# A change to a kernel

A Trainium2 kernel in raw Bass. Each change is traced through the code before it is run; then its result is given, and at the end why.

## The inputs

From the reference program:

~~~python
kernel_name = 'mk_gps_d1_gnn_r32_9541a4'
~~~

The reference program's inputs, by name, type and shape:

~~~text
x: float32 [3125, 256]
src: int32 [50000]
dst: int32 [50000]
edge_weight: float32 [50000]
L0_gnn_eps: float32 [1]
L0_gnn_w1: float32 [256, 256]
L0_gnn_b1: float32 [256]
L0_gnn_w2: float32 [256, 256]
L0_gnn_b2: float32 [256]
L0_mix_Wq: float32 [256, 256]
L0_mix_Wk: float32 [256, 256]
L0_mix_Wv: float32 [256, 256]
L0_mix_Wm: float32 [256, 256]
L0_mix_W1: float32 [512, 512]
L0_mix_W2: float32 [512, 256]
L0_mix_g1: float32 [256]
L0_mix_b1: float32 [256]
L0_mix_g2: float32 [256]
L0_mix_b2: float32 [256]
L0_ffn_gate_w: float32 [256, 8]
L0_ffn_gate_b: float32 [8]
L0_ffn_W1: float32 [8, 256, 512]
L0_ffn_b1: float32 [8, 512]
L0_ffn_W2: float32 [8, 512, 256]
L0_ffn_b2: float32 [8, 256]
~~~

## The kernel

This version passes the check below. Parts that the changes do not touch are left out, as marked.

~~~python
from contextlib import ExitStack
import concourse.bass as bass
from concourse import mybir
F32 = mybir.dt.float32
I32 = mybir.dt.int32
F32R = mybir.dt.float32r
ALU = mybir.AluOpType
ACT = mybir.ActivationFunctionType
AX = mybir.AxisListType
P = 128
WIN = 64
WIDE = 400
LN_EPS = 1e-5
ATT_EPS = 1e-6
class Steps:
    def __init__(self, sem):
        self.sem, self.before, self.here, self.loop = sem, 0, 0, 0
    def enter(self, i, per):
        self.before, self.here, self.loop, self.per = self.before + self.here, 0, i * per, per
    def leave(self, n):
        assert self.here == self.per, (self.here, self.per)
        self.before, self.here, self.loop = self.before + n * self.per, 0, 0
    def mark(self, ins):
        ins.then_inc(self.sem, 1)
        self.here += 1
        return self.loop + (self.before + self.here)
def graph_layer(nc, a, out):
    N, D = a["x"].shape
    E = a["src"].shape[0]
    NT = -(-N // P)
    NP = NT * P
    LAST = N - (NT - 1) * P
    KH = D // P
    EG = 4 * P
    CH = EG // P
    GROUPS = -(-E // EG)
    FULL = (GROUPS - 2) // 16 * 16
    NCH = GROUPS * CH
    NB = 5
    STAGES = 5
    RING, HOTS, WINS = 32, 4, 3
    STEP_GROUPS = [2, 2, 2, 2] + [3 if n % 2 == 0 else 2 for n in range(NT - 5)] + [3, 3, 3, 3, 3]
    assert KH == 2 and E % 16 == 0 and FULL == GROUPS - 2 and sum(STEP_GROUPS) + NT == GROUPS
    H1 = a["L0_mix_W1"].shape[1]
    NE, _, HE = a["L0_ffn_W1"].shape
    HC = HE // P
    HEADS = 8
    DH = D // HEADS
    PAIRS = 2 * N
    XT_TILES = (PAIRS + NE * (P - 1)) // P
    XT_TILES += XT_TILES % 2
    ctx = ExitStack()
    sb = lambda n, s, d=F32: ctx.enter_context(nc.sbuf_tensor(n, s, d))
    sem = lambda n: ctx.enter_context(nc.semaphore(n))
    bank = [ctx.enter_context(nc.psum_tensor(f"bank{i}", [P, 512], F32)) for i in range(8)]
    ds = bass.ds
    xn_rows = nc.dram_tensor("xn_rows", [NP, D], F32, kind="Internal").ap()
    xn2_rows = nc.dram_tensor("xn2_rows", [NP, D], F32, kind="Internal").ap()
    results = nc.dram_tensor("expert_results", [2 * NP + XT_TILES * P, D], F32, kind="Internal").ap()
    SIZES = dict(mix_w=KH * 5 * D + 2 * KH * H1 + H1 // P * D + KH * D, spare=8 * D, xT=KH * NP, aggT=KH * NP, e_w1=KH * NE * HE, q_w2=NE * HC * D)
    with ExitStack() as whole:
        flat = {n: whole.enter_context(nc.sbuf_tensor(n, [P, size], F32)) for n, size in SIZES.items()}
# ... lines 63 to 65 left out
    def weight(k, n):
        placed[0] += k * n
        return mix_w[:, placed[0] - k * n:placed[0]].rearrange("p (k n) -> p k n", k=k)
# ... lines 69 to 88 left out
    eb2 = e_b2[:, :]
    halves = lambda t: t.rearrange("p (h n) -> p h n", h=KH)
# ... lines 91 to 95 left out
    c_loc = sb("c_loc", [P, NCH]); c_w = sb("c_w", [P, NCH]); c_dst = sb("c_dst", [P, NCH]); c_src = sb("c_src", [P, NCH], I32)
    base = sb("base", [1, -(-GROUPS // 8) * 8], I32)
    READY = 6
    SHORT = 2 * CH - READY
    far = sb("far", [1, 4]); flag = sb("flag", [1, 1], I32); idx = sb("idx", [P, 1], I32)
    order = sb("order", [1, -(-(GROUPS + SHORT) // CH) * CH]); ahead = sb("ahead", [1, GROUPS]); sorted_ = sb("sorted", [P, 1]); shift2 = sb("shift2", [P, NT])
    onehot = spare[:, 0:HOTS * CH * WIN].rearrange("p (b j n) -> p b j n", b=HOTS, j=CH)
    stats = sb("stats", [P, NT, 6]); mv = sb("mv", [P, NT, 2])
    std = sb("std", [P, NT]); rstd = sb("rstd", [P, NT])
    std2 = sb("std2", [P, NT, 2]); inv2 = sb("inv2", [P, NT, 2])
    kqe = [eb2[:, b * 2 * D:(b + 1) * 2 * D] for b in range(2)]
    k_t = [eb2[:, (4 + b) * D:(5 + b) * D] for b in range(2)]
    tail = q_w2[:, KH * NP:NE * HC * D]
    x_t = [tail[:, b * (D + 1):(b + 1) * (D + 1)] for b in range(3)]
    kx = eb2[:, D:3 * D]
    xn2 = lambda t: x_t[t % 3][:, 0:D]
    xn2T = [eb2[:, (1 + b) * D:(2 + b) * D] for b in range(2)]
    hT = spare[:, 4 * D:6 * D].rearrange("p (h n) -> p h n", n=P)
    z2, z1 = spare[:, 6 * D:7 * D], spare[:, 7 * D:8 * D]
    kxT = spare[:, 4 * D:6 * D]; kvT = halves(z2)
    kvm = tail[:, 3 * (D + 1):3 * (D + 1) + KH * D].rearrange("p (m n) -> p m n", m=KH)
    ks_bd = halves(tail[:, 3 * (D + 1) + KH * D:3 * (D + 1) + (KH + 1) * D])
    mT, den, mzT = halves(eb2[:, 6 * D:7 * D]), eb2[:, 7 * D:8 * D], halves(eb2[:, 0:D])
    def mlp_bank(t):
        return bank[7] if t < 5 else bank[1] if t == NT - 1 else bank[6]
    def g1T(t):
        return halves(eb2[:, 6 * D:7 * D] if t < 5 else eb2[:, 4 * D:5 * D] if t == NT - 1 else eb2[:, 3 * D:4 * D])
    logits = sb("logits", [P, NT, NE])
    ks = sb("ks", [P, KH]); b2sum = sb("b2sum", [P, D])
    st2 = sb("st2", [P, 2, 6]); mv2 = sb("mv2", [P, 2, 2]); sd2 = sb("sd2", [P, 2]); rs2 = sb("rs2", [P, 2])
    S = {n: sem(n) for n in (
        "first_loaded", "rest_loaded", "edges_loaded", "pads", "w_cleared", "consts", "masks", "dve", "src_cast", "edge_rows", "edge_cols", "src_ready", "cols_ready", "flag_ready",
        "ln_var", "ln_std", "ln_shift", "xs_last", "mlp_loaded", "sp_past", "xs_ready", "xs_T", "xT_done", "xn_stored", "eps_ready", "agg_set",
        "kv_steps", "kv_sums", "pe_kq", "kq_min", "kq_exp", "kq_ready", "kx_acc", "den_sum", "den_ready",
        "onehots", "win_ready", "win_added", "x_summed", "pool_past", "dve_past", "act_past", "pe_past",
        "mT_ready", "m_ready", "mv_ready", "sd_ready", "z1_ready", "zT_ready",
        "mzT_ready", "h_ready", "hT_ready", "m2_ready", "mv2_ready", "sd2_ready", "m2_free", "agg_ready",
        "sorted_sum", "sorted_ready", "g1_ready", "g1T_ready", "g2_ready", "g2_done", "row_done")}
    gath_done = [sem(f"gath_done{s}") for s in range(RING // CH)]
    dve_steps = Steps(S["dve"])
    def dve_link(eng, ins):
        eng.wait_ge(S["dve"], dve_steps.mark(ins))
    def load_values(engine, cells, most, why):
        _, values = nc.values_load_multi_w_load_instructions(cells, engines=[engine], min_val=0, max_val=most, skip_runtime_bounds_check_because=why)
        return values
    rows = lambda w: w.rearrange("(c p) n -> p c n", p=P)
    cols = lambda v: v.rearrange("(c p) -> p c", p=P)
    spread = lambda v: v.partition_broadcast(P)
    CHUNKS = NT // NB
    T_BANKS = (bank[0], bank[1], bank[7])
# ... lines 146 to 148 left out
    def sp_prologue(sp):
# ... lines 150 to 158 left out
        for c in (*range(CHUNKS - 2), CHUNKS - 1, CHUNKS - 2):
            sp.wait_ge(S["xs_last" if c == CHUNKS - 1 else "xs_ready"], NB if c == CHUNKS - 1 else (c + 1) * NB)
            sp.dma_start(xn_rows[c * NB * P:(c + 1) * NB * P, :].rearrange("(j p) d -> p j d", p=P), xs[:, c * NB:(c + 1) * NB, :]).then_inc(S["xn_stored"], 16)
    def pool_prologue(pool):
# ... lines 163 to 187 left out
    def act_prologue(act):
        LAST_ROW = E - EG
        for n, (t, v) in enumerate(((r_int[:, 0, :], a["dst"]), (r_int[:, 1, :], a["src"]), (r_w, a["edge_weight"]))):
            act.dma_start(t[0:FULL, :], v[0:FULL * EG].rearrange("(g e) -> g e", e=EG)).then_inc(S["edges_loaded"], 16)
        act.wait_ge(S["w_cleared"], 1)
        for n, (t, v) in enumerate(((r_int[:, 0, :], a["dst"]), (r_int[:, 1, :], a["src"]), (r_w, a["edge_weight"]))):
            act.dma_start(t[FULL:FULL + 1, :], v[FULL * EG:(FULL + 1) * EG].rearrange("(g e) -> g e", e=EG)).then_inc(S["edges_loaded"], 16)
            skip = (FULL + 1) * EG - LAST_ROW if n == 2 else 0
            act.dma_start(t[FULL + 1:FULL + 2, skip:EG], v[LAST_ROW + skip:E].rearrange("(g e) -> g e", g=1)).then_inc(S["edges_loaded"], 16)
        act.wait_ge(S["consts"], 1)
        act.activation(sd2[:, 0:1], epsln[:, :], ACT.Sqrt, bias=epsln[:, 0:1])
        def root(c):
            act.wait_ge(S["ln_var"], c + 1)
            act.activation(std[:, c * NB:(c + 1) * NB], mv[:, c * NB:(c + 1) * NB, 1], ACT.Sqrt, bias=epsln[:, 0:1]).then_inc(S["ln_std"], 1)
        def normalise(c):
            act.wait_ge(S["ln_shift"], c + 1)
            for t in tiles_of(c):
                act.activation(xs[:, t, :], xres[:, t, :], ACT.Identity, scale=rstd[:, t:t + 1], bias=shift2[:, t:t + 1]).then_inc(S["xs_ready"], 1)
        def turn(c):
            for t in tiles_of(c):
                act.wait_ge(S["xs_T"], t + 1)
                act.activation(xT[:, :, t * P:(t + 1) * P], halves(T_BANKS[t % 3][:, 0:D]), ACT.Copy).then_inc(S["xT_done"], 1)
        def keep_columns(n, t):
            act.wait_ge(S["edge_cols"], n + 2)
            act.activation(t[:, :].rearrange("p (g j) -> p j g", j=CH), bank[3 + n][:, 0:NCH].rearrange("p (j g) -> p j g", j=CH), ACT.Copy).then_inc(S["cols_ready"], 1)
        root(0)
        act.wait_ge(S["edges_loaded"], 144)
        act.activation(r_src[0:GROUPS, :], r_int[0:GROUPS, 1, :], ACT.Copy).then_inc(S["src_cast"], 1)
        for c in range(CHUNKS - 1):
            root(c + 1)
# ... lines 218 to 224 left out
    def set_sums(dve, c):
        nodes = slice(c * NB * P, (c + 1) * NB * P)
        dve.wait_ge(S["xT_done"], (c + 1) * NB)
        dve.tensor_scalar(aggT[:, :, nodes], xT[:, :, nodes], eps1[:, 0:1], None, ALU.mult).then_inc(S["agg_set"], 1)
    def dve_prologue(dve):
        def moments_of(c):
            dve.wait_ge(x_loaded[c], 32 if c == CHUNKS - 1 else 16)
            for t in tiles_of(c):
                ins = dve.bn_stats(stats[:, t, :], xres[:, t, :])
            dve_link(dve, ins)
            for t in tiles_of(c):
                ins = dve.bn_aggr(mv[:, t, :], stats[:, t, :])
            ins.then_inc(S["ln_var"], 1)
        def shift_of(c):
            tiles_ = slice(c * NB, (c + 1) * NB)
            dve.wait_ge(S["ln_std"], c + 1)
            dve_link(dve, dve.reciprocal(rstd[:, tiles_], std[:, tiles_]))
            dve.scalar_tensor_tensor(out=shift2[:, tiles_], in0=mv[:, tiles_, 0], scalar=-1.0, in1=rstd[:, tiles_], op0=ALU.mult, op1=ALU.mult).then_inc(S["ln_shift"], 1)
        dve.memset(r_w[FULL:FULL + 2, :], 0.0).then_inc(S["w_cleared"], 1)
        moments_of(0)
        for c in range(1, CHUNKS):
# ... lines 246 to 277 left out
    def pe_prologue(pe):
        def turn(c):
            for t in tiles_of(c):
                if t < (CHUNKS - 1) * NB:
                    pe.wait_ge(S["xs_ready"], t + 1)
                else:
                    pe.wait_ge(S["xs_last"], t - (CHUNKS - 1) * NB + 1)
                if t >= 3:
                    pe.wait_ge(S["xT_done"], t - 2)
                for h in range(KH):
                    ins = pe.transpose(T_BANKS[t % 3][:, h * P:(h + 1) * P], xs[:, t, h * P:(h + 1) * P], ident[:, :])
                ins.then_inc(S["xs_T"], 1)
        corner = ident[0:GROUPS, 0:GROUPS]
        def edge_turn(n, t):
            for j in range(CH):
                ins = pe.transpose(bank[2 + n][:, j * GROUPS:(j + 1) * GROUPS], t[0:GROUPS, j * P:(j + 1) * P], corner)
            ins.then_inc(S["edge_cols"], 1)
        pe.wait_ge(S["masks"], 1)
        pe.wait_ge(S["src_cast"], 1)
        edge_turn(0, r_src)
        for c in range(CHUNKS):
            if c == CHUNKS - 2:
# ... lines 300 to 302 left out
                for n in range(2):
                    ins = pe.matmul(bank[6][0:1, n * P:n * P + GROUPS], r_stat[0:GROUPS, n:n + 1], corner, start=True, stop=True)
                ins.then_inc(S["edge_cols"], 1)
            turn(c)
    ps_kq, ps_kx = [bank[0], bank[1]], [bank[2], bank[5]]
    ps_kxT, ps_kvT, ps_kvm = bank[6], bank[7], bank[1]
    ps_m, ps_hid, ps_m2 = bank[1], bank[5], bank[7]
    ps_nd, ps_zT = bank[0][:, 0:D], bank[0][:, D:2 * D]
    STEPS2 = NT + STAGES - 1
    FIRST_GROUP = [NT + sum(STEP_GROUPS[:i]) for i in range(STEPS2)]
    def full_at(t):
        last = t * CH + READY + 2
        by_group = next((i for i in range(STEPS2) if last < FIRST_GROUP[i] + STEP_GROUPS[i]), STEPS2)
        return max(t + STAGES - 1, by_group)
    full = [[t for t in range(NT) if full_at(t) == i] for i in range(STEPS2 + 1)]
    turned = [[]] + full[:STEPS2 - 1]
    TAIL = full[STEPS2 - 1] + full[STEPS2]
    turned_by = lambda i: sum(len(v) for v in turned[:i])
    assert all(len(v) <= 1 for v in turned) and len(TAIL) <= 3 and not any(turned[:STAGES])
    ps_n = lambda t: (ps_m2, ps_hid, bank[0])[TAIL.index(t)] if t in TAIL else ps_m2
    def win(g):
        return ([bank[3], bank[4], bank[6]] if g < NT else [bank[3], bank[4], bank[2]])[g % WINS]
    def sp_graph(sp):
        rest = ((g_w1[:, :, :], rows(a["L0_gnn_w1"])), (g_w2[:, :, :], rows(a["L0_gnn_w2"])), (g_b1[:, :], cols(a["L0_gnn_b1"])),
                (w_kv[:, :, D:2 * D], rows(a["L0_mix_Wv"])), (w_m[:, :, :], rows(a["L0_mix_Wm"])), (m_g1[:, :], cols(a["L0_mix_g1"])), (m_b1[:, :], cols(a["L0_mix_b1"])),
                (w_1[:, :, :], rows(a["L0_mix_W1"])), (w_2[:, :, :], rows(a["L0_mix_W2"])), (row_g2[:, :], spread(a["L0_mix_g2"])),
                (gate_w[:, :, :], rows(a["L0_ffn_gate_w"])), (gate_b[:, :], spread(a["L0_ffn_gate_b"])))
        sp.wait_ge(S["xn_stored"], 16 * CHUNKS)
        for t in range(NT):
            b = t % 3
            if t >= 3:
                sp.wait_ge(S["kx_acc"], t - 2)
                sp.wait_ge(S["x_summed"], t - 2)
            sp.dma_start(x_t[b][:, 0:D], xn_rows[t * P:(t + 1) * P, :]).then_inc(x_got[b], 16)
            if 2 <= t < 2 + len(rest):
                w, v = rest[t - 2]
                sp.dma_start(w, v, allow_slow_non_contiguous=True).then_inc(S["mlp_loaded" if t < 5 else "rest_loaded"], 16)
    MLP, REST = 16 * 3, 16 * 9
    def pool_graph(pool):
        pool.wait_ge(S["src_ready"], 1)
        pool.wait_ge(S["xn_stored"], 16 * CHUNKS)
        for c in range(NCH):
            if c < NT:
                pool.wait_ge(S["xs_T"], c + 1)
            if c >= RING and c % CH == 0:
                pool.wait_ge(S["win_ready"], (c - RING) // CH + 1)
            pool.indirect_dma_start(out=ring[c % RING], out_offset=None, in_=xn_rows[:, :],
                                    in_offset=bass.IndirectOffsetOnAxis(ap=c_src[:, c:c + 1], axis=0)).then_inc(gath_done[c // CH % (RING // CH)], 16)
    def pe_group(pe, g):
        if g >= WINS:
            pe.wait_ge(S["win_added"], g - WINS + 1)
        pe.wait_ge(S["onehots"], g + 1)
        for j in range(CH):
            c = g * CH + j
            s = c % RING
            if j == 0:
                pe.wait_ge(gath_done[s // CH], 16 * CH * (c // RING + 1))
            for m in range(KH):
                ins = pe.matmul(win(g)[:, m * WIN:(m + 1) * WIN], ring[s][:, m * P:(m + 1) * P], onehot[:, g % HOTS, j, :],
                                start=(j == 0 and m == 0), stop=(j == CH - 1), skip_group_check=True)
        ins.then_inc(S["win_ready"], 1)
        if g >= READY and (g - READY) % CH == 0:
            pe_g1(pe, (g - READY) // CH)
        if g > READY and (g - READY) % CH == 1:
            pe_g2(pe, (g - READY) // CH)
    def pe_g1(pe, t):
        if t == 0:
            pe.wait_ge(S["mlp_loaded"], MLP)
            pe.wait_ge(S["sorted_ready"], 1)
        pe.wait_ge(S["win_added"], min(t * CH + READY, GROUPS))
        if 0 < t < NT - 1:
            pe.wait_ge(S["g2_done"], t)
        if t == 5:
            pe.wait_ge(S["kv_steps"], 3)
        for m in range(KH):
            for k in range(KH):
                ins = pe.matmul(mlp_bank(t)[:, m * P:(m + 1) * P], g_w1[:, k, m * P:(m + 1) * P], aggT[:, k, t * P:(t + 1) * P], start=(k == 0), stop=(k == KH - 1))
        ins.then_inc(S["g1_ready"], 1)
    def pe_g2(pe, t):
        pe.wait_ge(S["g1T_ready"], t + 1)
        for k in range(KH):
            ins = pe.matmul(mlp_bank(t)[:, D:2 * D], g1T(t)[:, k, :], g_w2[:, k, :], start=(k == 0), stop=(k == KH - 1))
        ins.then_inc(S["g2_ready"], 1)
    def pe_graph(pe):
        def sum_kx(t):
            n = P if t < NT - 1 else LAST
            pe.wait_ge(x_got[t % 3], 16 * (t // 3 + 1))
            pe.wait_ge(S["kq_ready"], t + 1)
            for m in range(KH):
                ins = pe.matmul(ps_kx[m][:, 0:D + 1], k_t[t % 2][0:n, m * P:(m + 1) * P], x_t[t % 3][0:n, :], start=(t == 0), stop=(t == NT - 1), skip_group_check=True)
            ins.then_inc(S["kx_acc"], 1)
        pe.wait_ge(S["first_loaded"], 16 * 5)
        pe.wait_ge(S["xT_done"], NT)
        for t in range(NT):
# ... lines 397 to 403 left out
                    ins = pe.matmul(kq[:, D + m * P:D + (m + 1) * P], w_q[:, k, m * P:(m + 1) * P], xT[:, k, t * P:(t + 1) * P], start=(k == 0), stop=(k == KH - 1))
            ins.then_inc(S["pe_kq"], 1)
            if t == 0:
                pe.wait_ge(S["flag_ready"], 1)
                pe.matmul(bank[7][:, 0:1], ones[0:1, :], far[0:1, 1:2], start=True, stop=True).then_inc(S["sorted_sum"], 1)
                pe.wait_ge(S["cols_ready"], 3)
                pe.wait_ge(S["src_ready"], 1)
            if t > 0:
                sum_kx(t - 1)
                pe_group(pe, t - 1)
        sum_kx(NT - 1)
        pe_group(pe, NT - 1)
        def transpose_kx():
            pe.wait_ge(S["kv_steps"], 1)
            pe.wait_ge(S["win_added"], NT - 1)
            for m in range(KH):
                for c in range(KH):
                    ins = pe.transpose(ps_kxT[:, m * D + c * P:m * D + (c + 1) * P], kx[:, m * D + c * P:m * D + (c + 1) * P], ident[:, :])
            ins.then_inc(S["kv_sums"], 1)
        def times_wv():
            pe.wait_ge(S["rest_loaded"], REST)
            pe.wait_ge(S["kv_steps"], 3)
            pe.wait_ge(S["g2_done"], 5)
            for m in range(KH):
                for c in range(KH):
                    ins = pe.matmul(ps_kvT[:, m * P:(m + 1) * P], w_kv[:, c, D + m * P:D + (m + 1) * P], kxT[:, m * D + c * P:m * D + (c + 1) * P],
                                    start=(c == 0), stop=(c == KH - 1))
            ins.then_inc(S["kv_sums"], 1)
        def times_wm():
            pe.wait_ge(S["kv_steps"], 4)
            for m in range(KH):
                ins = pe.matmul(ps_kvm[:, m * D:(m + 1) * D], kvT[:, m, :], w_m[:, m, :], start=True, stop=True)
            ins.then_inc(S["kv_sums"], 1)
        def turn(t):
            pe.wait_ge(S["n2_ready"], t + 1)
            for h in range(KH):
                ins = pe.transpose(ps_n(t)[:, D + h * P:D + (h + 1) * P], xn2(t)[:, h * P:(h + 1) * P], ident[:, :])
            ins.then_inc(S["n2_T"], 1)
        def score(t):
            pe.wait_ge(S["n2T_ready"], t + 1)
            for k in range(KH):
                ins = pe.matmul(ps_n(t)[:, 0:NE], xn2T[t % 2][:, k * P:(k + 1) * P], gate_w[:, k, :], start=(k == 0), stop=(k == KH - 1))
            ins.then_inc(S["logit_ready"], 1)
        for i in range(STEPS2):
            here = range(FIRST_GROUP[i], FIRST_GROUP[i] + STEP_GROUPS[i])
            if i >= 4:
                pe.wait_ge(S["hT_ready"], i - 3)
# ... lines 451 to 467 left out
            for t in turned[i]:
                pe.wait_ge(S["m2_free"], i - 2)
                turn(t)
            for g in here[1:2]:
                pe_group(pe, g)
            for t in turned[i]:
                score(t)
# ... lines 475 to 481 left out
                times_wv()
            if 1 <= i < NT + 1:
                pe.wait_ge(S["mT_ready"], i)
                if i == 1:
                    pe.wait_ge(S["kv_steps"], 5)
                for k in range(KH):
                    ins = pe.matmul(ps_m[:, 0:D], mT[:, k, :], kvm[:, k, :], start=(k == 0), stop=(k == KH - 1))
                ins.then_inc(S["m_ready"], 1)
            if i == 0:
                times_wm()
                pe.wait_ge(S["kv_steps"], 2)
            for g in here[2:]:
                pe_group(pe, g)
            if i < NT:
                if i >= 2:
                    pe.wait_ge(S["mzT_ready"], i - 1)
                for m in range(KH):
                    ins = pe.matmul(ps_nd[:, m * P:(m + 1) * P], ks_bd[:, m, :], qT[:, m, i * P:(i + 1) * P], start=True, stop=True)
                ins.then_inc(S["den_sum"], 1)
        pe_g1(pe, NT - 2)
        pe_g1(pe, NT - 1)
# ... lines 503 to 516 left out
    def dve_graph(dve):
        first_of = {}
        def build(g):
            at = lambda v: v[:, g * CH:(g + 1) * CH].unsqueeze(2).to_broadcast([P, CH, WIN])
            hot = onehot[:, g % HOTS, :, :]
            dve_link(dve, dve.tensor_tensor(hot, at(c_loc), iota_w[:, 0:WIN].unsqueeze(1).to_broadcast([P, CH, WIN]), ALU.is_equal))
            dve.tensor_tensor(hot, hot, at(c_w), ALU.mult).then_inc(S["onehots"], 1)
        def add(g):
            if g % 8 == 0:
                n = min(8, GROUPS - g)
                for k, v in enumerate(load_values(mybir.EngineType.DVE, base[0:1, g:g + n], N, "a group's first node is a dst")):
                    first_of[g + k] = v
            dve.wait_ge(S["win_ready"], g + 1)
            if g >= READY and (g - READY) % CH == 0:
                dve.wait_ge(S["g1_ready"], (g - READY) // CH + 1)
            if g > 0:
                dve.wait_ge(S["win_added"], g)
            v = aggT[:, :, ds(first_of[g], WIN)]
            dve.tensor_tensor(v, v, win(g)[:, 0:KH * WIN].rearrange("p (h n) -> p h n", h=KH), ALU.add).then_inc(S["win_added"], 1)
            if g + HOTS < GROUPS:
                build(g + HOTS)
            if g > READY and (g - READY) % CH == 2:
                add_g2((g - READY) // CH)
        row = lambda t: xres[:, t, :]
        terms = [0] * NT
        def arrived(t, done, count):
            terms[t] += 1
            if terms[t] == 2:
                dve.wait_ge(S[done], count)
                dve_link(dve, dve.bn_stats(stats[:, t, :], row(t)))
                dve.bn_aggr(mv[:, t, :], stats[:, t, :]).then_inc(S["var_ready"], 1)
        def settle(t):
            dve.wait_ge(S["std_ready"], TAIL[0] + t + 1)
            dve_link(dve, dve.reciprocal(inv2[:, t, 0:1], std2[:, t, 0:1]))
            dve.wait_ge(S["n2_T"], t - 2)
            dve.wait_ge(n2_stored[t % 3], 16 * (t // 3))
            dve.tensor_scalar(xn2(t), row(t), mv[:, t, 0:1], inv2[:, t, 0:1], ALU.subtract, ALU.mult).then_inc(S["n2_ready"], 1)
        def invert(t):
            dve.wait_ge(S["std_ready"], 2 * t + 2)
            dve.reciprocal(inv2[:, t, :], std2[:, t, :]).then_inc(S["inv_ready"], 1)
        def keep_logits(t):
            dve.wait_ge(S["logit_ready"], t + 1)
            dve.tensor_tensor(logits[:, t, :], ps_n(t)[:, 0:NE], gate_b[:, :], ALU.add).then_inc(S["logit_kept"], 1)
        def add_g2(t):
            dve.wait_ge(S["g2_ready"], t + 1)
            dve.scalar_tensor_tensor(out=row(t), in0=mlp_bank(t)[:, D:2 * D], scalar=sorted_[:, 0:1], in1=row(t), op0=ALU.mult, op1=ALU.add).then_inc(S["g2_done"], 1)
            arrived(t, "g2_done", t + 1)
        dve.wait_ge(S["cols_ready"], 2)
        for g in range(HOTS):
            build(g)
        for c in range(3, CHUNKS):
            set_sums(dve, c)
        dve.wait_ge(S["sorted_sum"], 1)
        dve.tensor_copy(sorted_[:, :], bank[7][:, 0:1]).then_inc(S["sorted_ready"], 1)
        dve.wait_ge(S["flag_ready"], 1)
        dve.wait_ge(S["agg_set"], CHUNKS)
        for t in range(NT):
            b = t % 2
            dve.wait_ge(S["pe_kq"], t + 1)
            dve.tensor_scalar(kqe[b], ps_kq[b][:, :], 0.0, None, ALU.min).then_inc(S["kq_min"], 1)
            if t >= 2:
                add(t - 2)
            dve.wait_ge(S["kq_exp"], t + 1)
            if t >= 2:
                dve.wait_ge(S["kx_acc"], t - 1)
            dve.scalar_tensor_tensor(out=k_t[b], in0=ps_kq[b][:, 0:D], scalar=0.0, in1=kqe[b][:, 0:D], op0=ALU.max, op1=ALU.add)
            dve.scalar_tensor_tensor(out=qT[:, :, t * P:(t + 1) * P], in0=halves(ps_kq[b][:, D:2 * D]), scalar=0.0, in1=halves(kqe[b][:, D:2 * D]),
                                     op0=ALU.max, op1=ALU.add).then_inc(S["kq_ready"], 1)
            dve_link(dve, dve.tensor_tensor(row(t), row(t), b2sum[:, :], ALU.add))
            dve.wait_ge(x_got[t % 3], 16 * (t // 3 + 1))
            dve.tensor_tensor(row(t), row(t), x_t[t % 3][:, 0:D], ALU.add).then_inc(S["x_summed"], 1)
        add(NT - 2)
        dve.wait_ge(S["masks"], 5)
        dve.wait_ge(S["kx_acc"], NT)
        for m in range(KH):
            dve.tensor_copy(kx[:, m * D:(m + 1) * D], ps_kx[m][:, 0:D])
            ins = dve.tensor_copy(ks[:, m:m + 1], ps_kx[m][:, D:D + 1])
        dve_link(dve, ins)
        dve.sem_inc(S["kv_steps"], 1)
        for m in range(KH):
            ins = dve.tensor_scalar(ks_bd[:, m, :], heads[:, :], ks[:, m:m + 1], None, ALU.mult)
        ins.then_inc(S["kv_steps"], 1)
        dve.sem_inc(S["m2_free"], 1)
        add(NT - 1)
        def copy_kxT():
            dve.wait_ge(S["kv_sums"], 1)
            dve.tensor_copy(kxT, ps_kxT[:, :]).then_inc(S["kv_steps"], 1)
        def diagonal():
            dve.wait_ge(S["kv_sums"], 2)
            for m in range(KH):
                ins = dve.scalar_tensor_tensor(out=kvT[:, m, :], in0=heads[:, :], scalar=1.0 / N, in1=ps_kvT[:, m * P:(m + 1) * P], op0=ALU.mult, op1=ALU.mult)
            ins.then_inc(S["kv_steps"], 1)
        def copy_kvm():
            dve.wait_ge(S["kv_sums"], 3)
            dve.tensor_copy(kvm, ps_kvm[:, :].rearrange("p (m n) -> p m n", m=KH)).then_inc(S["kv_steps"], 1)
        def moments(src, n, ready):
            dve_link(dve, dve.bn_stats(st2[:, n, :], src))
            dve.bn_aggr(mv2[:, n, :], st2[:, n, :]).then_inc(S[ready], 1)
        for i in range(STEPS2):
            here = range(FIRST_GROUP[i], FIRST_GROUP[i] + STEP_GROUPS[i])
            if i >= 4:
                dve.wait_ge(S["m2_ready"], i - 3)
# ... lines 619 to 626 left out
            if i >= 4:
# ... lines 628 to 631 left out
                arrived(i - 4, "row_done", i - 3)
            for g in here[1:2]:
                add(g)
            for t in turned[i]:
                keep_logits(t)
            if i == 0:
                diagonal()
            if 1 <= i < NT + 1:
                dve.wait_ge(S["m_ready"], i)
                moments(ps_m[:, 0:D], 0, "mv_ready")
                dve.wait_ge(S["sd_ready"], i)
                dve_link(dve, dve.reciprocal(rs2[:, 0:1], sd2[:, 0:1]))
                dve.tensor_scalar(z1, ps_m[:, 0:D], mv2[:, 0, 0:1], rs2[:, 0:1], ALU.subtract, ALU.mult).then_inc(S["z1_ready"], 1)
            if i == 0:
                copy_kvm()
            for g in here[2:]:
                add(g)
            if i < NT:
                dve.wait_ge(S["den_ready"], i + 1)
                dve_link(dve, dve.reciprocal(den, den))
                dve.scalar_tensor_tensor(out=mT, in0=qT[:, :, i * P:(i + 1) * P], scalar=float(N), in1=halves(den),
                                         op0=ALU.mult, op1=ALU.mult).then_inc(S["mT_ready"], 1)
        for t in range(NT - 2, NT):
            add_g2(t)
            settle(t - 1)
# ... lines 657 to 660 left out
        dve.wait_ge(S["logit_kept"], NT)
        return taken
    def act_graph(act):
        def relu(t):
            act.wait_ge(S["g1_ready"], t + 1)
            for m in range(KH):
                ins = act.activation(g1T(t)[:, m, :], mlp_bank(t)[:, m * P:(m + 1) * P], ACT.Relu, bias=g_b1[:, m:m + 1])
            ins.then_inc(S["g1T_ready"], 1)
        def relu_after(g):
            if g == READY:
                act.wait_ge(S["mlp_loaded"], MLP)
            if g >= READY and (g - READY) % CH == 0:
                relu((g - READY) // CH)
        def roots(t):
            act.wait_ge(S["var_ready"], t + 1)
            act.activation(std2[:, t, 0:1], mv[:, t, 1:2], ACT.Sqrt, bias=epsln[:, 0:1]).then_inc(S["std_ready"], 1)
            if t in TAIL:
                return
            act.wait_ge(S["std_ready"], 2 * t + 1)
            act.activation(std2[:, t, 1:2], std2[:, t, 0:1], ACT.Copy, scale=-1.0).then_inc(S["std_ready"], 1)
        def normalise(t):
            act.wait_ge(S["inv_ready"], t + 1)
            act.activation(shift2[:, t:t + 1], mv[:, t, 0:1], ACT.Copy, scale=inv2[:, t, 1:2]).then_inc(S["shift_ready"], 1)
            if t >= 3:
                act.wait_ge(S["n2_T"], t - 2)
                act.wait_ge(n2_stored[t % 3], 16 * (t // 3))
            act.wait_ge(S["shift_ready"], t + 1)
            act.activation(xn2(t), xres[:, t, :], ACT.Identity, scale=inv2[:, t, 0:1], bias=shift2[:, t:t + 1]).then_inc(S["n2_ready"], 1)
        def keep_turned(t):
            act.wait_ge(S["n2_T"], t + 1)
            act.activation(xn2T[t % 2], ps_n(t)[:, D:2 * D], ACT.Copy).then_inc(S["n2T_ready"], 1)
        for t in range(NT):
            act.wait_ge(S["kq_min"], t + 1)
            act.activation(kqe[t % 2], kqe[t % 2], ACT.Exp).then_inc(S["kq_exp"], 1)
            relu_after(t - 1)
        relu_after(NT - 1)
        for i in range(STEPS2):
            here = range(FIRST_GROUP[i], FIRST_GROUP[i] + STEP_GROUPS[i])
            if i >= 4:
                act.wait_ge(S["mv2_ready"], i - 3)
                act.activation(sd2[:, 1:2], mv2[:, 1, 1:2], ACT.Sqrt, bias=epsln[:, 0:1]).then_inc(S["sd2_ready"], 1)
            for t in turned[i]:
                normalise(t)
            relu_after(here[0])
            if 3 <= i < NT + 3:
                act.wait_ge(S["h_ready"], i - 2)
                act.activation(hT[:, :, :], ps_hid[:, :].rearrange("p (o n) -> p o n", n=P), ACT.Relu).then_inc(S["hT_ready"], 1)
            for t in turned[i]:
                keep_turned(t)
            if i == STEPS2 - 1:
                for n in range(2):
                    take_top(act, n)
            for g in here[1:2]:
                relu_after(g)
            if 2 <= i < NT + 2:
                act.wait_ge(S["zT_ready"], i - 1)
# ... lines 717 to 742 left out
        S[n] = sem(n)
    WIDES = NP // WIDE
# ... lines 745 to 747 left out
    AGAIN, ROOT_STEPS = 4 * NT + 1, 64
    AGAIN_B = AGAIN + 4 + 3 * ROOT_STEPS
    half_var = shift2
    again_x, again_xT = spare[:, 0:D], spare[:, D:2 * D]
    def pool_far(pool):
        pool.wait_ge(S["flag_ready"], 1)
        taken, = load_values(mybir.EngineType.Pool, flag[0:1, 0:1], 1, "the outcome of a comparison")
        with pool.If(taken == 1):
# ... lines 756 to 763 left out
            for b in range(3):
                pool.wait_ge(n2_stored[b], 16 * len(range(b, NT, 3)))
            with pool.Fori(0, NT) as t:
                pool.wait_ge(S["again_vector"], t * 3 + (AGAIN_B + 1))
# ... lines 768 to 791 left out
            def after(n):
                dve.wait_ge(S["again_vector"], n)
                dve.sem_inc(S["dve_past"], 1)
            def tensor_done(n):
                dve.wait_ge(S["again_tensor"], n)
                dve.sem_inc(S["dve_past"], 1)
# ... lines 798 to 872 left out
    TN = NT * NE
    TT = XT_TILES
    taken = [0]
    def late(*shape):
        n = 1
        for d in shape:
            n *= d
        taken[0] += n
        v = agg_flat[:, KH * NP - taken[0]:KH * NP - taken[0] + n]
        return v if len(shape) == 1 else v.rearrange("p (a b) -> p a b", b=shape[-1])
# ... lines 883 to 900 left out
        S[n] = sem(n)
    SPLIT = HC - 1
# ... lines 903 to 912 left out
    POOL_LOWS = 2
# ... lines 914 to 918 left out
    def take_top(act, n):
        whole, top, _ = splits[n]
        act.wait_ge(whole_loaded[n], 16)
        act.activation(top.bitcast(F32R), whole, ACT.Copy).then_inc(S["top_taken"], 1)
    def take_low(eng, n):
        whole, top, low = splits[n]
        eng.wait_ge(S["top_taken"], n + 1)
        eng.tensor_tensor(low.bitcast(F32R), whole, top, ALU.subtract).then_inc(S["low_by_pool" if n < POOL_LOWS else "low_by_dve"], 1)
    xg_loaded = [sem(f"xg_loaded{b}") for b in range(2)]
    y_stored = [sem(f"y_stored{b}") for b in range(2)]
    def sp_norm(sp):
        def load_w1(n, groups):
            k, s = W1_PIECES[n]
            sp.wait_ge(S["win_ready"], groups)
            sp.dma_start(e_w1[:, k, s].rearrange("p (e n) -> p e n", n=HE),
                         a["L0_ffn_W1"][s.start // HE:s.stop // HE, k * P:(k + 1) * P, :].rearrange("e p n -> p e n"), allow_slow_non_contiguous=True).then_inc(w1_loaded[n], 16)
        def load_w2(c):
            sp.dma_start(e_w2[:, c, :].rearrange("p (e n) -> p e n", e=NE), a["L0_ffn_W2"][:, c * P:(c + 1) * P, :].rearrange("e p n -> p e n"),
                         allow_slow_non_contiguous=True).then_inc(w2_loaded[c], 16)
        def store(t):
            sp.wait_ge(S["n2_ready"], t + 1)
            sp.dma_start(xn2_rows[t * P:(t + 1) * P, :], xn2(t)).then_inc(n2_stored[t % 3], 16)
# ... lines 941 to 959 left out
        for b in range(3):
            sp.wait_ge(n2_stored[b], 16 * len(range(b, NT, 3)))
        sp.wait_ge(S["n2_T"], NT)
        load_w2(3)
        sp.wait_ge(S["agg_ready"], 1)
        sp.dma_start(e_b2[:, :], a["L0_ffn_b2"].rearrange("e n -> (e n)").partition_broadcast(P), allow_slow_non_contiguous=True).then_inc(b2_loaded, 16)
    def pool_norm(pool):
        def ramp(out, pattern, start, by_partition):
            pool.iota(out, pattern=pattern, base=start, channel_multiplier=by_partition, allow_small_or_imprecise_dtypes=True).then_inc(S["pool_consts"], 1)
        ramp(rev[:, :], [[-1, NE]], NE, 0)
        ramp(jt[:, :], [[1, TT]], 0, 0)
        ramp(tile_nr[:, :, :], [[NT, 2], [1, NT]], 1, 0)
        ramp(in_tile[:, :], [[0, 1]], 0, 1)
        ramp(no_row[:, :], [[P, TT]], 2 * NP + 1, 1)
        pool.wait_ge(S["row_done"], NT)
        for n in range(POOL_LOWS):
            take_low(pool, n)
# ... lines 977 to 984 left out
    def dve_router(dve):
        L = lambda ins: dve_link(dve, ins)
# ... lines 987 to 1057 left out
    def act_router(act):
        act.activation(sd2[:, 0:1], epsln[:, :], ACT.Exp)
        act.wait_ge(S["soft"], 1)
        act.activation(probs[:, :, :], rtmp[:, :, :], ACT.Exp).then_inc(S["soft"], 1)
        act.wait_ge(S["agg_ready"], 1)
        for n in range(3, len(splits)):
            take_top(act, n)
        act.wait_ge(S["pool_consts"], 5)
        for c in range(2 * CHUNKS):
            act.wait_ge(S["hits"], c + 1)
            act.activation(hot_tile[:, c % 2, :, TT:2 * TT].bitcast(F32R), hit[:, c % 2], ACT.Copy, scale=in_tile[:, 0:1]).then_inc(S["hots_ready_b"], 1)
# ... lines 1069 to 1084 left out
    def piece(n, part=False):
        cut[0] += 2 * n
        views = [v[:, cut[0] - 2 * n:cut[0]].rearrange("p (b n) -> p b n", b=2) for v in (work, parts["aggT"])]
        return views if part else views[0]
# ... lines 1089 to 1092 left out
    def split_product(pe, out, x_top, x_low, w_top, w_low, columns, first, last):
        parts = ((x_top, w_top), (x_top, w_low), (x_low, w_top))
        for n, (x, w) in enumerate(parts):
            ins = pe.matmul(out, x.bitcast(F32R), w[:, columns].bitcast(F32R), start=(first and n == 0), stop=(last and n == len(parts) - 1))
        return ins
    STEPS = XT_TILES // 2
    BATCH = 4
    def busy(i, stage):
        return 0 <= i - stage < STEPS
    def load_experts(engine, table, i):
        if i % BATCH == 0 and i < STEPS:
            n = min(2 * BATCH, TT - 2 * i)
            for k, v in enumerate(load_values(engine, ti_exp[0:1, 2 * i:2 * i + n], NE - 1, "a count of NE - 1 comparisons")):
                table[2 * i + k] = v
    def pool_experts(pool):
        def gather(i):
            for b in range(2):
                pool.indirect_dma_start(out=xg[:, b, :], out_offset=None, in_=xn2_rows[:, :],
                                        in_offset=bass.IndirectOffsetOnAxis(ap=from_row[:, 2 * i + b:2 * i + b + 1], axis=0)).then_inc(xg_loaded[b], 16)
        def scatter(i):
            for b in range(2):
                pool.wait_ge(S["y_ready"], i * 2 + b + 1)
                pool.indirect_dma_start(out=results[:, :], out_offset=bass.IndirectOffsetOnAxis(ap=to_row[:, 2 * i + b:2 * i + b + 1], axis=0),
                                        in_=ye[:, b, :], in_offset=None).then_inc(y_stored[b], 16)
        for b in range(3):
            pool.wait_ge(n2_stored[b], 16 * len(range(b, NT, 3)))
        pool.wait_ge(S["rows_ready"], 3)
        gather(0)
# ... lines 1121 to 1126 left out
    def pe_experts(pe):
        e_of = {}
        def step(i):
            if busy(i, 3):
                for b in range(2):
                    e = e_of[(i - 3) * 2 + b]
                    pe.wait_ge(S["he_split"], (i - 3) * 2 + b + 1)
                    if i == 3 and b == 0:
                        pe.wait_ge(w2_loaded[SPLIT], 16)
                        pe.wait_ge(S["low_by_dve"], len(splits) - POOL_LOWS)
                    if i > 3:
                        pe.wait_ge(S["y_ready"], (i - 4) * 2 + b + 1)
# ... lines 1139 to 1165 left out
        pe.wait_ge(S["low_by_pool"], POOL_LOWS)
        pe.wait_ge(S["low_by_dve"], len(splits) - 2 - POOL_LOWS)
        for i in range(STEPS + 3):
            step(i)
# ... lines 1170 to 1190 left out
        def split(whole, top, low, done, before_):
            dve.tensor_copy(top.bitcast(F32R), whole).then_inc(S[done + "_top"], 1)
            dve.wait_ge(S[done + "_top"], before_ + 1)
            dve.tensor_tensor(low.bitcast(F32R), whole, top, ALU.subtract).then_inc(S[done], 1)
# ... lines 1195 to 1222 left out
    PIECES = [4, 4, 4, 4, 4, 2, 2]
# ... lines 1224 to 1227 left out
        S[n] = sem(n)
    y_got = [sem(f"y_got{n}") for n in range(len(PIECES))]
    def sp_combine(sp):
        for b in range(2):
            sp.wait_ge(y_stored[b], 16 * STEPS)
        for k in range(2):
            sp.dma_start(y_of[k][0:LAST, NT - 1, :], results[k * NP + (NT - 1) * P:k * NP + N, :]).then_inc(S["last_loaded"], 16)
        for n, (lo, tiles) in enumerate(zip(piece_at, PIECES)):
            for k in range(2):
                sp.dma_start(y_of[k][:, lo:lo + tiles, :], results[k * NP + lo * P:k * NP + (lo + tiles) * P, :].rearrange("(j p) d -> p j d", p=P)).then_inc(y_got[n], 16)
    def dve_combine(dve):
        done = [0]
        def combine(tiles, n):
            for t in tiles:
                y0 = y_of[0][0:n, t, :]
                dve.scalar_tensor_tensor(out=y0, in0=y0, scalar=wts[0:n, 0, t:t + 1], in1=xres[0:n, t, :], op0=ALU.mult, op1=ALU.add).then_inc(S["comb"], 1)
            for t in tiles:
                done[0] += 1
                y0 = y_of[0][0:n, t, :]
                dve.wait_ge(S["comb"], done[0])
                dve.scalar_tensor_tensor(out=y0, in0=y_of[1][0:n, t, :], scalar=wts[0:n, 1, t:t + 1], in1=y0, op0=ALU.mult, op1=ALU.add).then_inc(S["o_ready"], 1)
# ... lines 1249 to 1254 left out
    def act_combine(act):
        act.wait_ge(S["o_ready"], 1)
        act.dma_start(out[(NT - 1) * P:N, :], y_of[0][0:LAST, NT - 1, :]).then_inc(S["o_stored"], 16)
        for lo, tiles in zip(piece_at, PIECES):
            act.wait_ge(S["o_ready"], 1 + lo + tiles)
            act.dma_start(out[lo * P:(lo + tiles) * P, :].rearrange("(j p) d -> p j d", p=P), y_of[0][:, lo:lo + tiles, :]).then_inc(S["o_stored"], 16)
        act.wait_ge(S["o_stored"], 16 * (len(PIECES) + 1))
    with nc.Block() as block:
        @block.sync
        def _(sp):
            sp_prologue(sp)
            sp_graph(sp)
            sp_norm(sp)
            sp_combine(sp)
        @block.gpsimd
        def _(pool):
            pool_prologue(pool)
            pool_graph(pool)
            pool_far(pool)
            pool_norm(pool)
            pool_experts(pool)
        @block.scalar
        def _(act):
            act_prologue(act)
            act_graph(act)
            act_router(act)
            act_experts(act)
            act_combine(act)
        @block.vector
        def _(dve):
            dve_prologue(dve)
            taken = dve_graph(dve)
            dve_far(dve, taken)
            dve_router(dve)
            dve_experts(dve)
            dve_combine(dve)
        @block.tensor
        def _(pe):
            pe_prologue(pe)
            pe_graph(pe)
            pe_far(pe)
            pe_router(pe)
            pe_experts(pe)
    ctx.close()
_OUTS = [((3125, 256), "float32")]
def kernel(**inputs):
# ... lines 1301 to 1305 left out
    for name, value in inputs.items():
        v = _np.ascontiguousarray(value)
        arrays[f"in_{name}"] = v
        args[name] = nc.dram_tensor(f"in_{name}", v.shape, mybir.dt.from_np(v.dtype), kind="ExternalInput").ap()
    shape, dtype = _OUTS[0]
    out = nc.dram_tensor("out_0", shape, mybir.dt.from_np(_np.dtype(dtype)), kind="ExternalOutput").ap()
# ... lines 1312 to 1315 left out
~~~

## The check

Each version is built for the chip and then run in the instruction-level simulator with its race detector on. The run must end, and the outputs must be finite and agree with the reference within bounds. A version can fail by a data race, a semaphore race, a deadlock, NaN or inf, wrong values, a read of memory that it has not written, or a refusal by the build. The simulator fills memory that was never written with NaN and refuses most reads of bytes that still belong to an earlier tile.

## Change 1, to the kernel above

~~~diff
--- before.py
+++ after.py
@@ -39,8 +39,12 @@
     NB = 5
     STAGES = 5
     RING, HOTS, WINS = 32, 4, 3
-    STEP_GROUPS = [2, 2, 2, 2] + [3 if n % 2 == 0 else 2 for n in range(NT - 5)] + [3, 3, 3, 3, 3]
-    assert KH == 2 and E % 16 == 0 and FULL == GROUPS - 2 and sum(STEP_GROUPS) + NT == GROUPS
+    SKIPPED = (1, 2, 9, 17)
+    GROUP_AFTER, FIRST = {}, NT - len(SKIPPED)
+    for t in range(NT + 1):
+        GROUP_AFTER[t] = [] if t == 0 or t in SKIPPED else [sum(len(v) for v in GROUP_AFTER.values())]
+    STEP_GROUPS = [3, 4, 3, 3] + [3 if n % 2 == 0 else 2 for n in range(NT - 5)] + [3, 3, 3, 3, 2]
+    assert KH == 2 and E % 16 == 0 and FULL == GROUPS - 2 and sum(STEP_GROUPS) + FIRST == GROUPS
     H1 = a["L0_mix_W1"].shape[1]
     NE, _, HE = a["L0_ffn_W1"].shape
     HC = HE // P
@@ -116,10 +120,11 @@
     kvm = tail[:, 3 * (D + 1):3 * (D + 1) + KH * D].rearrange("p (m n) -> p m n", m=KH)
     ks_bd = halves(tail[:, 3 * (D + 1) + KH * D:3 * (D + 1) + (KH + 1) * D])
     mT, den, mzT = halves(eb2[:, 6 * D:7 * D]), eb2[:, 7 * D:8 * D], halves(eb2[:, 0:D])
+    EARLY_MLP = (FIRST - 1 - READY) // CH + 1
     def mlp_bank(t):
-        return bank[7] if t < 5 else bank[1] if t == NT - 1 else bank[6]
+        return bank[7] if t < EARLY_MLP else bank[1] if t == NT - 1 else bank[6]
     def g1T(t):
-        return halves(eb2[:, 6 * D:7 * D] if t < 5 else eb2[:, 4 * D:5 * D] if t == NT - 1 else eb2[:, 3 * D:4 * D])
+        return halves(eb2[:, 6 * D:7 * D] if t < EARLY_MLP else eb2[:, 4 * D:5 * D] if t == NT - 1 else eb2[:, 3 * D:4 * D])
     logits = sb("logits", [P, NT, NE])
     ks = sb("ks", [P, KH]); b2sum = sb("b2sum", [P, D])
     st2 = sb("st2", [P, 2, 6]); mv2 = sb("mv2", [P, 2, 2]); sd2 = sb("sd2", [P, 2]); rs2 = sb("rs2", [P, 2])
@@ -309,7 +314,7 @@
     ps_m, ps_hid, ps_m2 = bank[1], bank[5], bank[7]
     ps_nd, ps_zT = bank[0][:, 0:D], bank[0][:, D:2 * D]
     STEPS2 = NT + STAGES - 1
-    FIRST_GROUP = [NT + sum(STEP_GROUPS[:i]) for i in range(STEPS2)]
+    FIRST_GROUP = [FIRST + sum(STEP_GROUPS[:i]) for i in range(STEPS2)]
     def full_at(t):
         last = t * CH + READY + 2
         by_group = next((i for i in range(STEPS2) if last < FIRST_GROUP[i] + STEP_GROUPS[i]), STEPS2)
@@ -321,7 +326,7 @@
     assert all(len(v) <= 1 for v in turned) and len(TAIL) <= 3 and not any(turned[:STAGES])
     ps_n = lambda t: (ps_m2, ps_hid, bank[0])[TAIL.index(t)] if t in TAIL else ps_m2
     def win(g):
-        return ([bank[3], bank[4], bank[6]] if g < NT else [bank[3], bank[4], bank[2]])[g % WINS]
+        return ([bank[3], bank[4], bank[6]] if g < FIRST else [bank[3], bank[4], bank[2]])[g % WINS]
     def sp_graph(sp):
         rest = ((g_w1[:, :, :], rows(a["L0_gnn_w1"])), (g_w2[:, :, :], rows(a["L0_gnn_w2"])), (g_b1[:, :], cols(a["L0_gnn_b1"])),
                 (w_kv[:, :, D:2 * D], rows(a["L0_mix_Wv"])), (w_m[:, :, :], rows(a["L0_mix_Wm"])), (m_g1[:, :], cols(a["L0_mix_g1"])), (m_b1[:, :], cols(a["L0_mix_b1"])),
@@ -372,7 +377,7 @@
         pe.wait_ge(S["win_added"], min(t * CH + READY, GROUPS))
         if 0 < t < NT - 1:
             pe.wait_ge(S["g2_done"], t)
-        if t == 5:
+        if t == EARLY_MLP:
             pe.wait_ge(S["kv_steps"], 3)
         for m in range(KH):
             for k in range(KH):
@@ -410,12 +415,14 @@
                 pe.wait_ge(S["src_ready"], 1)
             if t > 0:
                 sum_kx(t - 1)
-                pe_group(pe, t - 1)
+            for g in GROUP_AFTER[t]:
+                pe_group(pe, g)
         sum_kx(NT - 1)
-        pe_group(pe, NT - 1)
+        for g in GROUP_AFTER[NT]:
+            pe_group(pe, g)
         def transpose_kx():
             pe.wait_ge(S["kv_steps"], 1)
-            pe.wait_ge(S["win_added"], NT - 1)
+            pe.wait_ge(S["win_added"], FIRST)
             for m in range(KH):
                 for c in range(KH):
                     ins = pe.transpose(ps_kxT[:, m * D + c * P:m * D + (c + 1) * P], kx[:, m * D + c * P:m * D + (c + 1) * P], ident[:, :])
@@ -423,7 +430,7 @@
         def times_wv():
             pe.wait_ge(S["rest_loaded"], REST)
             pe.wait_ge(S["kv_steps"], 3)
-            pe.wait_ge(S["g2_done"], 5)
+            pe.wait_ge(S["g2_done"], EARLY_MLP)
             for m in range(KH):
                 for c in range(KH):
                     ins = pe.matmul(ps_kvT[:, m * P:(m + 1) * P], w_kv[:, c, D + m * P:D + (m + 1) * P], kxT[:, m * D + c * P:m * D + (c + 1) * P],
@@ -488,9 +495,10 @@
                     ins = pe.matmul(ps_m[:, 0:D], mT[:, k, :], kvm[:, k, :], start=(k == 0), stop=(k == KH - 1))
                 ins.then_inc(S["m_ready"], 1)
             if i == 0:
+                pe_group(pe, here[2])
                 times_wm()
                 pe.wait_ge(S["kv_steps"], 2)
-            for g in here[2:]:
+            for g in here[2 + (i == 0):]:
                 pe_group(pe, g)
             if i < NT:
                 if i >= 2:
@@ -574,8 +582,8 @@
             b = t % 2
             dve.wait_ge(S["pe_kq"], t + 1)
             dve.tensor_scalar(kqe[b], ps_kq[b][:, :], 0.0, None, ALU.min).then_inc(S["kq_min"], 1)
-            if t >= 2:
-                add(t - 2)
+            for g in GROUP_AFTER[t - 1] if t > 0 else []:
+                add(g)
             dve.wait_ge(S["kq_exp"], t + 1)
             if t >= 2:
                 dve.wait_ge(S["kx_acc"], t - 1)
@@ -585,7 +593,8 @@
             dve_link(dve, dve.tensor_tensor(row(t), row(t), b2sum[:, :], ALU.add))
             dve.wait_ge(x_got[t % 3], 16 * (t // 3 + 1))
             dve.tensor_tensor(row(t), row(t), x_t[t % 3][:, 0:D], ALU.add).then_inc(S["x_summed"], 1)
-        add(NT - 2)
+        for g in GROUP_AFTER[NT - 1]:
+            add(g)
         dve.wait_ge(S["masks"], 5)
         dve.wait_ge(S["kx_acc"], NT)
         for m in range(KH):
@@ -597,7 +606,8 @@
             ins = dve.tensor_scalar(ks_bd[:, m, :], heads[:, :], ks[:, m:m + 1], None, ALU.mult)
         ins.then_inc(S["kv_steps"], 1)
         dve.sem_inc(S["m2_free"], 1)
-        add(NT - 1)
+        for g in GROUP_AFTER[NT]:
+            add(g)
         def copy_kxT():
             dve.wait_ge(S["kv_sums"], 1)
             dve.tensor_copy(kxT, ps_kxT[:, :]).then_inc(S["kv_steps"], 1)
@@ -643,8 +653,9 @@
                 dve_link(dve, dve.reciprocal(rs2[:, 0:1], sd2[:, 0:1]))
                 dve.tensor_scalar(z1, ps_m[:, 0:D], mv2[:, 0, 0:1], rs2[:, 0:1], ALU.subtract, ALU.mult).then_inc(S["z1_ready"], 1)
             if i == 0:
+                add(here[2])
                 copy_kvm()
-            for g in here[2:]:
+            for g in here[2 + (i == 0):]:
                 add(g)
             if i < NT:
                 dve.wait_ge(S["den_ready"], i + 1)
@@ -692,8 +703,10 @@
         for t in range(NT):
             act.wait_ge(S["kq_min"], t + 1)
             act.activation(kqe[t % 2], kqe[t % 2], ACT.Exp).then_inc(S["kq_exp"], 1)
-            relu_after(t - 1)
-        relu_after(NT - 1)
+            for g in GROUP_AFTER[t]:
+                relu_after(g)
+        for g in GROUP_AFTER[NT]:
+            relu_after(g)
         for i in range(STEPS2):
             here = range(FIRST_GROUP[i], FIRST_GROUP[i] + STEP_GROUPS[i])
             if i >= 4:
~~~

### Trace

1. Hunks in order:
 - `SKIPPED`, `GROUP_AFTER`, `FIRST`, new `STEP_GROUPS`: which edge groups run in the kq phase and in each pipeline step.
 - `EARLY_MLP`: when `mlp_bank` (bank 7 to bank 6) and `g1T` (eb2 6D to 3D) switch.
 - `FIRST_GROUP`, `win`: based on `FIRST`; banks 3, 4, 6, then 3, 4, 2.
 - `pe_g1`: the `kv_steps` 3 wait moves to `t == EARLY_MLP`.
 - PE kq loop: groups from `GROUP_AFTER[t]`; `transpose_kx` waits `win_added` FIRST; `times_wv` waits `g2_done` EARLY_MLP.
 - PE and DVE step 0: `here[2]` goes before `times_wm` / `copy_kvm`.
 - DVE kq loop: adds `GROUP_AFTER[t-1]`, then [NT-1] and [NT].
 - ACT kq loop: `relu_after` over `GROUP_AFTER[t]`.

2. Counts. N = 3125 gives NT = 25 and FIRST = 21. The old sum was 8+50+15 = 73, and with 25 that makes GROUPS = 98. The new sum is 13+50+14 = 77, and 77+21 = 98, so the assert holds. The list still has 4+20+5 = 29 entries = STEPS2. `GROUP_AFTER[t]` sums the lists before the new key is stored: 3 gives [0], 8 gives [5], 9 is empty, 10 gives [6], 16 gives [12], 18 gives [13], 24 gives [19], 25 gives [20]. These are groups 0 to 20, each once.

3. Do the three engines agree in the kq phase? PE at t runs `GROUP_AFTER[t]`; DVE at t runs `GROUP_AFTER[t - 1]`, then [24] and [25] afterwards; ACT at t runs [t], then [25]. All cover 0..20 in order. For a cycle, take t = 10: PE issues kq 10 and `sum_kx(9)` (`kq_ready` 10), then group 6. It waits for `win_added` 4, then `pe_g1(0)` waits for `win_added` 6. Group 5 was issued at PE t = 8, and DVE adds it in its t = 9. No need points forward. ACT's relu(0) follows its exp 10 and waits on `g1_ready` 1, which PE issues. `pe_g2(0)` comes at group 7, one iteration later. At t = 24, group 19 calls `pe_g2(3)`, which waits `g1T_ready` 4; relu(3) belongs to group 18, ACT's t = 23. Every wait points backward.

4. EARLY_MLP = (20-6)//4+1 = 4. Early `pe_g1` runs at groups 6, 10, 14, 18, `pe_g2` at 7, 11, 15, 19, and `add_g2` at 8, 12, 16, 20. So `g2_done` reaches 4 inside DVE's `add(20)`, before the step loop. `times_wv` then writes bank 7 only after `g2_done` 4, so DVE's last read of the early MLP output is finished.

5. Bank 6. `win(20)` has 20 % 3 = 2 and is bank 6, the very last early group. Could `transpose_kx` overwrite it before it is added? Its wait is `pe.wait_ge(S["win_added"], FIRST)`, that is 21, met only by `add(20)`. DVE issues that add after `kv_steps` 1 and 2 and before the steps; it needs `win_ready` 21, which PE has already issued. The old NT-1 = 24 covered group 23, then the last on bank 6, so the changed constant fits the changed parity.

6. The first `mlp_bank(t)` on bank 6 is t = 4, at group 22 = `here[1]` of step 0 (21, 22, 23). It waits on `kv_steps` 3, which `copy_kxT` gives after reading bank 6. The old first was t = 5 at group 26, also `here[1]` of step 0 (25, 26), so the DVE position of the unseen `copy_kxT` call is needed at the same place. `g1T(4)` is eb2 3D:4D, the upper part of `kqe[1]`, last read by DVE at t = 23; PE's `sum_kx` waited for `kq_ready` 25 before `g1_ready` 5. kx spans D:3D and is disjoint. mT at 6D:7D is written after DVE has seen `g2_ready` 4, so PE has read `g1T(3)`.

7. Windows after the switch: 21 is bank 3 (last user 18, waits `win_added` 19), 22 is bank 4 (user 19, waits 20), 23 is bank 2, which was `ps_kx[0]`. `pe_group(23)` waits `win_added` 21, and `add(20)` follows the `dve_link` after the kx copies. Bank 2 is therefore read out.

8. Step 0, the added third group. PE: 22, `times_wv`, 23 (with `pe_g2(4)`), then `times_wm`. DVE: `add(22)`, `diagonal`, `add(23)`, `copy_kvm`. `pe_g2(4)` waits `g1T_ready` 5, and ACT's relu(4) is in its `here[1:2]`, printed with nothing blocked before it at i = 0. `diagonal` needs `kv_sums` 2 from `times_wv`; `add(23)` needs `win_ready` 24; `times_wm` needs `kv_steps` 4. The order closes in sequence.

9. Step 1 has four groups, 24 to 27, and this is a new shape. `pe_g1(5)` falls on 26 and `pe_g2(5)` on 27, both inside `here[2:]`. PE waits there for `g1T_ready` 6 before it issues `den_sum` 2. ACT's relu(5) must therefore come before its wait for that sum. ACT's loop over `here[2:]` and its den work are in left-out lines of `act_graph`. If den stood first, this would be a cycle; no earlier step had a g1 and its g2 both beyond `here[1]`. The printed PE and DVE loops put `here[2:]` before den, and the printed ACT loop follows that order as far as it shows. This is an unseen line and cannot carry a finding.

10. Other waits of step 1: `pe_g1(5)` needs `win_added` 26 (`add(25)`, DVE `here[1]`) and `g2_done` 5 (`add(24)` with `g2_ready` 5 from step 0). DVE's `add(26)` comes after z1, which needs `sd_ready` 1, a product of PE's m matmul before group 26. No loop here. Bank 6 is rewritten only after `g2_done` 5, so no collision: the Trainium skill's PSUM page counts any two engines on one bank and quadrant as a collision, and this wait orders them.

11. The tail. FIRST_GROUP is 21, 24, 28, 31, 34 and 34+5k at step 4+2k, then 84, 87, 90, 93, 96. `full_at`: 17 at 21, 18 at 22 (last = 80 in 79..81), 19 at 24, 20 at 25, 21 at 26 (92 in 90..92), 22 at 28, 23 and 24 at 29. TAIL stays [22, 23, 24], length 3; every `turned` list has at most one entry and the first five are empty. Tile 21 moves from `turned[28]` to `turned[27]`, waiting `m2_free` 25 by the general formula. `var_ready` still rises in tile order: 20 at step 25, 21 at step 26. Step 28 now holds 96 and 97, with `add_g2(22)` at 96; `pe_g1(23)` and `pe_g1(24)` still follow the loop.

12. `load_w1` waits on `win_ready` with group numbers; its calls in `sp_norm` are left out. The count per group is unchanged, and ring slots depend on c alone.

13. Weighing: no printed line gives a fault. The riskiest new PSUM access is `transpose_kx` on bank 6 after group 20, closed by the `win_added` FIRST wait. The remaining risk is ACT's unseen order in the four-group step, which would show as a deadlock. The forecast is a pass.

Verdict before the run: it passes the check (chance of passing: 80 in 100).

### Result

The version passed the check. It also gave the right result on a Trainium2 chip.

## Why change 1 passed

A near version failed with a data race:

~~~text
PsumBankConflict: PSUM bank conflict (core 0): DVE READ(bank6) and the earlier PE WRITE(bank6) both use PSUM bank 6, partitions 0-31, and nothing orders them: the earlier instruction is PE instruction #473 and engine DVE is only synchronized with PE instructions through #461.
Prior Instruction I-9568 :  PE Matmult out=[dt.float32@bank6_set+384:[[512, 128], [1, 128]]] in=[dt.float32@ident_set:[[128, 128], [1, 128]], dt.float32@e_b2_set+640:[[2048, 128], [1, 128]]] start_tensor_calc=True stop_tensor_calc=True is_transpose=True tile_size=(128, 128) tile_position=(0, 0)  update:S[kv_sums]++1
[cut]
~~~

From that version to this one:

~~~diff
--- before.py
+++ after.py
@@ -423,5 +423,5 @@
         def transpose_kx():
             pe.wait_ge(S["kv_steps"], 1)
-            pe.wait_ge(S["win_added"], FIRST - 1)
+            pe.wait_ge(S["win_added"], FIRST)
             for m in range(KH):
                 for c in range(KH):
~~~

The weakest place is bank 6, when it passes from edge windows to `ps_kxT`. With `FIRST` = 21, `win(g)` uses bank 6 for `g % WINS == 2`, so the last early group, 20, is on it. DVE reads that window in `add(20)`, issued only after `kv_steps` 1 and 2. `transpose_kx` then writes bank 6 from PE.

`kv_steps` 1 precedes `add(20)` and cannot cover it. The line that does is `pe.wait_ge(S["win_added"], FIRST)`: each `add` increments once, so the count 21 is reached only when `add(20)` has finished.

The near version waited for `FIRST - 1`, a count that `add(19)` already meets. Its message shows a PE transpose into `bank6_set+384` from `e_b2_set+640` with `update:S[kv_sums]++1`. With D = 256 that is the last transpose of `transpose_kx` (m = 1, c = 1). The unordered DVE read of bank 6 is likely `add(20)`; the message does not name it.

The rule, that two engines must not touch one PSUM bank and quadrant unordered, comes from the message and agrees with the Trainium skill's PSUM page. Another reuse checked, bank 2 for group 23, is closed by `win_added` 21 in `pe_group`, after the kx copies.

The trace in hindsight. Step 5 decided it: it put group 20 on bank 6 and named the `win_added` 21 wait, the very line by which the near version differs. Recounted and found right: 77 + 21 = 98 groups, `EARLY_MLP` = 4, the group lists, the first groups 21, 24, 28, 31, 34 and 84 to 96, and the tail [22, 23, 24].

Step 9 left a doubt about the order of ACT's work in the four-group step 1; the pass settles that it forms no cycle in the simulator. Step 6 relied on the left-out call of `copy_kxT`, and step 12 on left-out `load_w1` calls; both stayed assumptions until the run.

To carry over. When a change alters how many rotating PSUM windows are used before a bank gets another purpose, recompute which group is last on that bank and check that the next writer's wait count is reached only by that group's reader.
